# A change to a kernel

A Trainium2 kernel in raw Bass for eight cores. Each change is traced through the code before it is run; then its result is given, and at the end why.

## The inputs

From the reference program:

~~~python
kernel_name = 'mk_seq_preln_d1_jaxref_1024_4ea94b'
def setup_inputs(seed: int = 0):
    np.random.seed(seed)
    _w = jnp.asarray
    def _L0_attn_setup():
        import jax, jax.numpy as jnp
        import numpy as np
        B, T, D = (2, 2048, 1024)
        H = 16
        HD = D // H
        DL = 512
        NR = 64
        EPS = 1.1920929e-07
        def _rms_norm(x, w):
            ms = jnp.mean(jnp.square(x), axis=-1, keepdims=True)
            return x * jax.lax.rsqrt(ms + EPS) * w
        key = jax.random.key(seed)
        ks = jax.random.split(key, 10)
        s = 0.02
        return {'x': jax.random.normal(ks[0], (B, T, D), dtype=jnp.float32), 'W_DQ': jax.random.normal(ks[1], (DL, HD), dtype=jnp.float32) * s, 'W_UQ': jax.random.normal(ks[2], (HD, DL), dtype=jnp.float32) * s, 'W_DKV': jax.random.normal(ks[3], (2 * DL, HD), dtype=jnp.float32) * s, 'W_UKV': jax.random.normal(ks[4], (2 * HD, 2 * DL), dtype=jnp.float32) * s, 'W_QR': jax.random.normal(ks[5], (NR, HD), dtype=jnp.float32) * s, 'W_KR': jax.random.normal(ks[6], (NR, HD), dtype=jnp.float32) * s, 'W_O': jax.random.normal(ks[7], (HD, HD), dtype=jnp.float32) * s, 'q_norm_w': jnp.ones((HD,), dtype=jnp.float32), 'k_norm_w': jnp.ones((HD,), dtype=jnp.float32)}
    _L0_attn_in = _L0_attn_setup()
    def _L0_ffn_setup():
        import jax, jax.numpy as jnp
        import numpy as np
        N_EMBD = 1024
        N_STATE = 4096
        key = jax.random.key(seed)
        k_x, k_w1, k_b1, k_w2, k_b2 = jax.random.split(key, 5)
        x = jax.random.normal(k_x, (4, 2048, N_EMBD), dtype=jnp.float32)
        w1 = jax.random.normal(k_w1, (N_EMBD, N_STATE), dtype=jnp.float32) * (1.0 / np.sqrt(N_EMBD))
        b1 = jax.random.normal(k_b1, (N_STATE,), dtype=jnp.float32) * 0.02
        w2 = jax.random.normal(k_w2, (N_STATE, N_EMBD), dtype=jnp.float32) * (1.0 / np.sqrt(N_STATE))
        b2 = jax.random.normal(k_b2, (N_EMBD,), dtype=jnp.float32) * 0.02
        return {'x': x, 'w1': w1, 'b1': b1, 'w2': w2, 'b2': b2}
    _L0_ffn_in = _L0_ffn_setup()
    _d = {
        "L0_attn_x": _L0_attn_in["x"],
        "L0_attn_W_DQ": _L0_attn_in["W_DQ"],
        "L0_attn_W_UQ": _L0_attn_in["W_UQ"],
        "L0_attn_W_DKV": _L0_attn_in["W_DKV"],
        "L0_attn_W_UKV": _L0_attn_in["W_UKV"],
        "L0_attn_W_QR": _L0_attn_in["W_QR"],
        "L0_attn_W_KR": _L0_attn_in["W_KR"],
        "L0_attn_W_O": _L0_attn_in["W_O"],
        "L0_attn_q_norm_w": _L0_attn_in["q_norm_w"],
        "L0_attn_k_norm_w": _L0_attn_in["k_norm_w"],
        "L0_ffn_w1": _L0_ffn_in["w1"],
        "L0_ffn_b1": _L0_ffn_in["b1"],
        "L0_ffn_w2": _L0_ffn_in["w2"],
        "L0_ffn_b2": _L0_ffn_in["b2"],
    }
    _x0 = _d["L0_attn_x"]
    _d["L0_attn_x"] = jax.random.normal(jax.random.fold_in(jax.random.key(seed), 1), (32, 2048, 1024), dtype=_x0.dtype)
    del _x0
    return _d
~~~

## The kernel

This version passes the check below. Parts that the changes do not touch are left out, as marked.

~~~python
import numpy as np
import concourse.bass as bass
import concourse.mybir as mybir
from concourse.bass_utils import run_bass_kernel_spmd
from contextlib import ExitStack
F32 = mybir.dt.float32
BF16 = mybir.dt.bfloat16
AF = mybir.ActivationFunctionType
ALU = mybir.AluOpType
AX = mybir.AxisListType
B, T, D = 4, 2048, 1024
FF = 4096
H = 16
HD = 64
DL = 512
NFC = D // 128
NHC = FF // 128
NB = T // 512
NW = B * NB
NT = NW * 4
NPAIR = H // 2
NP = NW * NPAIR
NSLOT = NP * 4
LAG = 6
END = NSLOT + 26
LN_EPS = 1e-5
RMS_EPS = 1.1920929e-07
# ... lines 28 to 34 stand in the diff
    w, s = divmod(g, 32)
    b, qb = divmod(w, NB)
    return 32 * (b * 10 + qb * (qb + 1) // 2) + s * (qb + 1)
def first_slot(k):
    x = EVERY * (k + 1) + 28
    b, r = divmod(x, 10 * 32)
    qb = max(q for q in range(NB) if 16 * q * (q + 1) <= r)
    g = 32 * (NB * b + qb) + (r - 16 * qb * (qb + 1)) // (qb + 1)
# ... lines 43 to 53 stand in the diff
        m, part = divmod(gs - LAG, 4)
        nk = qb_of(m) + 1 if 0 <= m < NP else 0
        for i in range(max(ns, nk, 1)):
            if i < ns:
                yield "score", gs, i
            if i < nk:
                yield "block", m, part * nk + i
# ... lines 61 to 125 stand in the diff
    for kind, a, k in schedule():
        if kind == "context" and k == 4 * qb_of(a) + 3:
            done.append(a)
        if kind == "slot":
            ends[a] = done
# ... lines 131 to 133 left out
def tile_at(g, k):
    w, s = divmod(g, 32)
    tc, r = divmod(s - k, 5)
    if r == 0 and 0 <= tc < 4 and w + 1 < NW:
        yield (w + 1) * 4 + tc
def ffn_tile_at(g, k):
    for w in range(NW):
        start = first_slot(w) - 11 if w + 1 < NW else NSLOT + 11
        tc, r = divmod(g - start - k, 2)
        if r == 0 and 0 <= tc < 4:
            yield w, tc
def keys_at(g):
    w, s = divmod(g, 32)
    if 26 <= s < 30 and w + 1 < NW:
        yield w + 1, 2 * (s - 26)
def build_program():
    nc = bass.Bass("TRN2", target_bir_lowering=False)
    x_in = nc.dram_tensor("x", [B, T, D], F32, kind="ExternalInput").ap()
    wdq_d = nc.dram_tensor("WDQ", [DL, HD], F32, kind="ExternalInput").ap()
    wuq_d = nc.dram_tensor("WUQ", [HD, DL], F32, kind="ExternalInput").ap()
    wdkv_d = nc.dram_tensor("WDKV", [2 * DL, HD], F32, kind="ExternalInput").ap()
    wukv_d = nc.dram_tensor("WUKV", [2 * HD, 2 * DL], F32, kind="ExternalInput").ap()
    wqr_d = nc.dram_tensor("WQR", [HD, HD], F32, kind="ExternalInput").ap()
    wkr_d = nc.dram_tensor("WKR", [HD, HD], F32, kind="ExternalInput").ap()
    wo_d = nc.dram_tensor("WO", [HD, HD], F32, kind="ExternalInput").ap()
    qw_d = nc.dram_tensor("QNW", [HD], F32, kind="ExternalInput").ap()
    kw_d = nc.dram_tensor("KNW", [HD], F32, kind="ExternalInput").ap()
    w1_d = nc.dram_tensor("W1", [D, FF], F32, kind="ExternalInput").ap()
    b1_d = nc.dram_tensor("B1", [FF], F32, kind="ExternalInput").ap()
    w2_d = nc.dram_tensor("W2", [FF, D], F32, kind="ExternalInput").ap()
    b2_d = nc.dram_tensor("B2", [D], F32, kind="ExternalInput").ap()
    y_out = nc.dram_tensor("y", [B, T, D], F32, kind="ExternalOutput").ap()
    x2s = nc.dram_tensor("x2s", [B * T, D], F32, kind="Internal").ap()
# ... lines 167 to 173 stand in the diff
            return es.enter_context(nc.sbuf_tensor(name, shape, dt))
        def ps(name, shape, dt=F32):
            return es.enter_context(nc.psum_tensor(name, shape, dt))
        idlo = sb("idlo", [128, 128], BF16)
        idhi = sb("idhi", [128, 128], BF16)
        neg_q = sb("neg_q", [128, 128], BF16)
        neg_k = sb("neg_k", [128, 128], BF16)
        aux_w = sb("aux_w", [128, 128], BF16)
        ones_w = sb("ones_w", [128, HD], BF16)
        c_lneps = sb("c_lneps", [128, 1])
        c_rmseps = sb("c_rmseps", [128, 1])
        wqkv = sb("wqkv", [128, 192], BF16)
# ... lines 186 to 192 stand in the diff
        ps_pv = ps("ps_pv", [128, 512])
        ps_l = ps("ps_l", [128, 512])
        def sem(name):
            return nc.alloc_semaphore(name)
        def sems(name, k):
            return [nc.alloc_semaphore(f"{name}{i}") for i in range(k)]
        d_w = sem("d_w")
        po_chain = sem("po_chain")
        po_set = sem("po_set")
        pe_su = sem("pe_su")
        dv_su = sem("dv_su")
        d_wc = sem("d_wc")
        d_x = sems("d_x", 2)
        dv_bs = sem("dv_bs")
        dv_bn = sem("dv_bn")
        ac_lnv = sem("ac_lnv")
        ac_rstd = sem("ac_rstd")
        po_xh = sem("po_xh")
        d_xt = sems("d_xt", 2)
        d_x2l = sems("d_x2l", 2)
        dv_bs2 = sem("dv_bs2")
        dv_bn2 = sem("dv_bn2")
        ac_lnv2 = sem("ac_lnv2")
        ac_rstd2 = sem("ac_rstd2")
        po_x2h = sem("po_x2h")
        d_x2t = sems("d_x2t", 2)
        dv_ms = sem("dv_ms")
        ac_lnr = sem("ac_lnr")
        ac_rs = sem("ac_rs")
        po_xk = sem("po_xk")
        d_xq = sems("d_xq", 2)
        d_xk = sems("d_xk", 2)
        d_vs = sems("d_vs", 2)
        ac_vt = sem("ac_vt")
        ac_k3 = sem("ac_k3")
        d_ks = sems("d_ks", 2)
        d_kl = sems("d_kl", 3)
        d_vl = sems("d_vl", 2)
        pe_s = sem("pe_s")
        dv_s = sem("dv_s")
        dv_m8 = sem("dv_m8")
        dv_hi = sem("dv_hi")
        dv_lo = sem("dv_lo")
        d_mr = sems("d_mr", 2)
        pe_t = sem("pe_t")
        ac_ex = sem("ac_ex")
        pe_pv = sem("pe_pv")
        ac_ll = sem("ac_ll")
        ac_rl = sem("ac_rl")
        dv_cx = sem("dv_cx")
        d_cx = sems("d_cx", 2)
        d_xp = sems("d_xp", 3)
        po_res = sem("po_res")
        d_x2 = sems("d_x2", 3)
        d_ws = sems("d_ws", RING)
        pe_h = sem("pe_h")
# ... lines 249 to 258 stand in the diff
            id_f = tb("id_f", [128, 128])
            tri_q = tb("tri_q", [128, 128])
            tri_k = tb("tri_k", [128, 128])
            wdq_t = tb("wdq_t", [128, 4 * HD])
            wuq_t = tb("wuq_t", [HD, DL])
            wdkv_t = tb("wdkv_t", [128, 8 * HD])
            wukv_t = tb("wukv_t", [2 * HD, 2 * DL])
            wqr_t = tb("wqr_t", [HD, HD])
            wkr_t = tb("wkr_t", [HD, HD])
            wo_t = tb("wo_t", [HD, HD])
            wuqT = tb("wuqT", [128, 4 * HD])
            wukvT = tb("wukvT", [128, 8 * 2 * HD])
            wqrT = tb("wqrT", [HD, HD])
            woT = tb("woT", [HD, HD])
# ... lines 273 to 279 stand in the diff
            wv_t = tb("wv_t", [HD, HD])
            t1_t = tb("t1_t", [HD, HD])
        hT = sb("hT", [128, NHC * 512], BF16)
        with ExitStack() as att:
            def asb(name, shape, dt=BF16):
                return att.enter_context(nc.sbuf_tensor(name, shape, dt))
            xh = [asb(f"xh{i}", [128, D]) for i in range(2)]
            bst = [asb(f"bst{i}", [128, 12], F32) for i in range(2)]
            mv = [asb(f"mv{i}", [128, 2], F32) for i in range(2)]
            lnv = [asb(f"lnv{i}", [128, 1], F32) for i in range(2)]
            rstd = [asb(f"rstd{i}", [128, 1], F32) for i in range(2)]
            xl2 = [asb(f"xl2{i}", [128, D], F32) for i in range(2)]
            x2h = [asb(f"x2h{i}", [128, D]) for i in range(2)]
            bst2 = [asb(f"bst2{i}", [128, 12], F32) for i in range(2)]
            mv2 = [asb(f"mv2{i}", [128, 2], F32) for i in range(2)]
            lnv2 = [asb(f"lnv2{i}", [128, 1], F32) for i in range(2)]
# ... lines 296 to 304 stand in the diff
            qT = [asb(f"qT{i}", [128, NFC * 512]) for i in range(2)]
            xT = asb("xT", [128, NFC * 512])
            xkT = asb("xkT", [128, NFC * 512])
            xln = [asb(f"xln{i}", [128, D], F32) for i in range(2)]
            xq = asb("xq", [128, D])
            xk = asb("xk", [128, D])
            sq = asb("sq", [128, 2 * D])
            vtok = [asb(f"vtok{i}", [128, D]) for i in range(2)]
            kst = [asb(f"kst{i}", [128, 1024]) for i in range(2)]
            ms = asb("ms", [128, 32], F32)
            lnr = asb("lnr", [128, 32], F32)
            rs = asb("rs", [128, 32], F32)
            xp = [asb(f"xp{i}", [128, 512], F32) for i in range(3)]
            rl = asb("rl", [128, 512], F32)
            cx = [asb(f"cx{i}", [128, 512]) for i in range(2)]
            cxT = [asb(f"cxT{i}", [128, 512]) for i in range(2)]
            mcol = [asb(f"mcol{i}", [128, 32], F32) for i in range(2)]
            m8 = asb("m8", [128, 8], F32)
            mst = [asb(f"mst{i}", [128, 512]) for i in range(2)]
            mrow = [asb(f"mrow{i}", [128, 512]) for i in range(2)]
# ... lines 325 to 331 stand in the diff
            g.memset(tri_k[:], 0.0).then_inc(po_chain, 1)
            g.memset(aux_w[:], 0.0).then_inc(po_chain, 1)
            g.wait_ge(po_chain, 4)
            g.affine_select(out=id_f[:], in_=id_f[:], compare_op=ALU.not_equal,
                            fill=1.0, base=0, pattern=[[-1, 128]],
                            channel_multiplier=1).then_inc(po_set, 1)
            g.affine_select(out=tri_q[:], in_=tri_q[:], compare_op=ALU.is_ge,
                            fill=NEG_BIG, base=0, pattern=[[-1, 128]],
                            channel_multiplier=1).then_inc(po_set, 1)
            g.affine_select(out=tri_k[:], in_=tri_k[:], compare_op=ALU.is_ge,
                            fill=NEG_BIG, base=0, pattern=[[1, 128]],
                            channel_multiplier=-1).then_inc(po_set, 1)
            g.wait_ge(po_set, 3)
            g.memset(aux_w[0:2, :], -1.0).then_inc(po_set, 1)
            g.memset(aux_w[HD:HD + 2, :], -1.0).then_inc(po_set, 1)
            g.wait_ge(po_set, 5)
            g.memset(ones_w[:], 1.0).then_inc(po_set, 1)
            g.memset(c_lneps[:], LN_EPS).then_inc(po_set, 1)
            g.memset(c_rmseps[:], RMS_EPS).then_inc(po_set, 1)
            g.memset(idlo[:], 0.0).then_inc(po_set, 1)
            g.memset(idhi[:], 0.0).then_inc(po_set, 1)
            g.memset(neg_q[:], NEG_BIG).then_inc(po_set, 1)
# ... lines 354 to 359 stand in the diff
            def load_x(n):
                w, tc = divmod(n, 4)
                b, qb = divmod(w, NB)
                t0 = qb * 512 + tc * 128
                g.dma_start(out=xln[n % 2][:], in_=x_in[b, t0:t0 + 128, :]
                            ).then_inc(d_x[n % 2], 16)
            def load_k(n):
                w, p = divmod(n, NPAIR)
                b, qb = divmod(w, NB)
# ... lines 369 to 372 left out
                g.dma_start(out=k_sb[n % 3][:, 0:512 * (qb + 1)],
                            in_=k_s[b, p, :, 0:512 * (qb + 1)]).then_inc(d_kl[n % 3], 16)
            def load_v(n):
                w, p = divmod(n, NPAIR)
                b, qb = divmod(w, NB)
# ... lines 378 to 381 left out
                g.dma_start(out=v_sb[n % 2][:, 0:512 * (qb + 1)
                                            ].rearrange("p (t f) -> p t f", f=128),
                            in_=v_s[b, p, :, 0:4 * (qb + 1), :]
                            ).then_inc(d_vl[n % 2], 16)
            def load_xp(n):
                w, p = divmod(n, NPAIR)
                b, qb = divmod(w, NB)
                if n >= 3:
                    g.wait_ge(d_x2[n % 3], 16 * (n // 3))
                g.dma_start(out=xp[n % 3][:].rearrange("p (c f) -> p c f", f=128),
                            in_=x_in[b, qb * 512:(qb + 1) * 512, p * 128:(p + 1) * 128
                                     ].rearrange("(c k) f -> k c f", k=128)
                            ).then_inc(d_xp[n % 3], 16)
            def residual(n):
                w, p = divmod(n, NPAIR)
                g.wait_ge(d_cx[n % 2], 16 * (n // 2 + 1))
                g.wait_ge(d_xp[n % 3], 16 * (n // 3 + 1))
                g.tensor_tensor(out=xp[n % 3][:], in0=xp[n % 3][:], in1=cxT[n % 2][:],
                                op=ALU.add).then_inc(po_res, 1)
                g.wait_ge(po_res, n + 1)
                g.dma_start(out=x2s[w * 512:(w + 1) * 512, p * 128:(p + 1) * 128
# ... lines 403 to 405 left out
            def normalise(n):
# ... lines 407 to 411 left out
                g.tensor_scalar(out=xh[n % 2][:], in0=xln[n % 2][:], scalar1=mv[n % 2][:, 0:1],
                                scalar2=rstd[n % 2][:], op0=ALU.subtract, op1=ALU.mult
                                ).then_inc(po_xh, 1)
            def normalise2(j):
                g.wait_ge(d_x2l[j % 2], 16 * (j // 2 + 1))
                g.wait_ge(ac_rstd2, j + 1)
                if j >= 2:
                    g.wait_ge(d_x2t[j % 2], 16 * (j // 2))
# ... lines 420 to 443 stand in the diff
                n, qt = divmod(gs, 4)
                if 1 <= n <= NP and qt == 0:
                    load_xp(n - 1)
                if -1 <= n < NP - 1 and qt == 2:
                    load_k(n + 1)
                if 0 <= n < NP and qt == 3:
                    load_v(n)
                for nt in tile_at(gs, 1):
                    normalise(nt)
                    if nt + 2 < NT:
                        g.wait_ge(po_xh, nt + 1)
                        load_x(nt + 2)
                for wf, tc in ffn_tile_at(gs, 3):
                    normalise2(wf * 4 + tc)
                for nt in tile_at(gs, 9):
# ... lines 459 to 464 left out
                    g.tensor_tensor(out=xq[:].rearrange("p (h f) -> p h f", f=HD), in0=xh_h,
                                    in1=rs_h[:, :, 0:1].to_broadcast([128, H, HD]),
                                    op=ALU.mult)
                    g.tensor_tensor(out=xk[:].rearrange("p (h f) -> p h f", f=HD), in0=xh_h,
                                    in1=rs_h[:, :, 1:2].to_broadcast([128, H, HD]),
                                    op=ALU.mult).then_inc(po_xk, 1)
                for m in CTX_IN.get(gs - 2, ()):
                    residual(m)
                if -24 <= gs < -8:
                    j = gs + 24
                    if j < 8:
                        g.dma_start(out=w1_s[j].rearrange("p c h -> c p h"),
                                    in_=w1_d[:, j * 512:(j + 1) * 512
# ... lines 478 to 489 stand in the diff
            sy.dma_start(out=wuq_t[:], in_=wuq_d).then_inc(d_w, 16)
            sy.dma_start(out=wdkv_t[:].rearrange("p (c f) -> p c f", f=HD),
                         in_=wdkv_d.rearrange("(c p) f -> p c f", p=128)).then_inc(d_w, 16)
            sy.dma_start(out=wukv_t[:], in_=wukv_d).then_inc(d_w, 16)
            sy.dma_start(out=wqr_t[:], in_=wqr_d).then_inc(d_w, 16)
            sy.dma_start(out=wkr_t[:], in_=wkr_d).then_inc(d_w, 16)
            sy.dma_start(out=wo_t[:], in_=wo_d).then_inc(d_w, 16)
            sy.dma_start(out=qw_col[:], in_=qw_d.rearrange("(f o) -> f o", o=1)
                         ).then_inc(d_w, 16)
            sy.dma_start(out=kw_col[:], in_=kw_d.rearrange("(f o) -> f o", o=1)
# ... lines 500 to 507 stand in the diff
                sy.wait_ge(po_xh, n + 1)
                sy.dma_start_transpose(out=dst, in_=xh[n % 2][:]).then_inc(d_xt[n % 2], 16)
            def load_weights(c):
                if c >= 16 * NW:
                    return
                w, j = divmod(c, 16)
                if c == 0:
                    sy.wait_ge(d_wc, 16 * 16)
                if c >= RING:
                    sy.wait_ge(*consumed(c - RING))
# ... lines 518 to 546 stand in the diff
                n, qt = divmod(gs, 4)
                if gs == 24:
                    load_weights(0)
                    load_weights(1)
                if 1 <= n <= NP and qt == 0:
# ... lines 552 to 558 left out
                for m in CTX_IN.get(gs - 1, ()):
# ... lines 560 to 565 left out
                for nt in tile_at(gs, 2):
                    wn, tc = divmod(nt, 4)
# ... lines 568 to 570 left out
                for wf, tc in ffn_tile_at(gs, 0):
# ... lines 572 to 578 left out
                    sy.dma_start(out=xl2[j % 2][:], in_=x2s[j * 128:(j + 1) * 128, :]
                                 ).then_inc(d_x2l[j % 2], 16)
                for wf, tc in ffn_tile_at(gs, 4):
                    j = wf * 4 + tc
                    sy.wait_ge(po_x2h, j + 1)
                    if wf > 0 and tc == 0:
                        sy.wait_ge(pe_h, wf * NHC)
                    sy.dma_start_transpose(out=tile_of(x2T, tc), in_=x2h[j % 2][:]
                                           ).then_inc(d_x2t[j % 2], 16)
                for nt in tile_at(gs, 7):
                    wn, tc = divmod(nt, 4)
                    b, qb = divmod(wn, NB)
                    sy.wait_ge(ac_vt, 4 * nt + 4)
                    sy.dma_start(out=v_s[b, :, :, qb * 4 + tc, :].rearrange("r k f -> k r f"),
                                 in_=vtok[nt % 2][:].rearrange("p (r f) -> p r f", f=128)
                                 ).then_inc(d_vs[nt % 2], 16)
                for nt in tile_at(gs, 10):
                    wn, tc = divmod(nt, 4)
# ... lines 597 to 605 left out
                for wn, p in keys_at(gs):
                    b, qb = divmod(wn, NB)
                    i = p // 2
                    sy.wait_ge(ac_k3, 4 * wn + i + 1)
                    sy.dma_start(out=k_s[b, p:p + 2, :, qb * 512:(qb + 1) * 512
                                         ].rearrange("r k t -> k r t"),
                                 in_=kst[i % 2][:].rearrange("p (r t) -> p r t", t=512)
                                 ).then_inc(d_ks[i % 2], 16)
        def pe_program(t):
# ... lines 615 to 629 stand in the diff
            i.then_inc(pe_su, 1)
            t.wait_ge(dv_su, 2)
            for c in range(4):
                t.matmul(su_a[0:HD, 512:576], wuqT[:, c * HD:(c + 1) * HD], wdq_c[:, c, :],
                         start=(c == 0), stop=(c == 3))
            for c in range(4):
                t.matmul(su_a[0:HD, 576:640], wdq_c[:, c, :], wuqT[:, c * HD:(c + 1) * HD],
                         start=(c == 0), stop=(c == 3))
            for c in range(8):
                t.matmul(su_a[0:HD, 640:704], wukvT[:, c * 128:c * 128 + HD], wdkv_c[:, c, :],
                         start=(c == 0), stop=(c == 7))
            for c in range(8):
                t.matmul(su_a[0:HD, 704:768], wukvT[:, c * 128 + HD:(c + 1) * 128],
                         wdkv_c[:, c, :], start=(c == 0), stop=(c == 7))
            for c in range(8):
                i = t.matmul(su_a[0:HD, 768:832], wdkv_c[:, c, :],
                             wukvT[:, c * 128:c * 128 + HD], start=(c == 0), stop=(c == 7))
            i.then_inc(pe_su, 1)
            t.wait_ge(dv_su, 3)
            t.matmul(su_b[0:HD, 0:64], wqrT[:], qwwq[:], start=True, stop=True)
            t.matmul(su_b[0:HD, 64:128], wk_t[:], qkwwq[:], start=True, stop=True)
            t.matmul(su_b[0:HD, 128:192], wv_t[:], woT[:], start=True, stop=True
                     ).then_inc(pe_su, 1)
# ... lines 653 to 659 stand in the diff
                    t.wait_ge(*taken)
                return ps_t
            def score_unit(gs, ci):
                n, qt = divmod(gs, 4)
                w, p = divmod(n, NPAIR)
                qb = w % NB
                u = units_before(gs) + ci
                wd = min(512, 128 * (4 * qb + qt + 1) - ci * 512)
# ... lines 668 to 674 left out
                for hi in range(2):
                    r0 = hi * HD
                    i = t.matmul(ps_s[:, hi * 512:hi * 512 + wd],
                                 qT[w % 2][r0:r0 + HD, p * 512 + qt * 128:p * 512 + (qt + 1) * 128],
                                 k_sb[n % 3][r0:r0 + HD, ci * 512:ci * 512 + wd],
                                 start=True, stop=ci < qb)
                if ci == qb:
                    for hi in range(2):
                        r0 = hi * HD
                        t.matmul(ps_s[:, hi * 512 + wd - 128:hi * 512 + wd], idlo[r0:r0 + HD, :],
                                 neg_q[r0:r0 + HD, :], start=False, stop=False)
                    for hi in range(2):
                        r0 = hi * HD
                        i = t.matmul(ps_s[:, hi * 512 + wd - 64:hi * 512 + wd],
                                     idhi[r0:r0 + HD, :], neg_q[r0:r0 + HD, 0:HD],
                                     start=False, stop=True)
                i.then_inc(pe_s, 1)
            def key_block(m, kb):
                w, p = divmod(m, NPAIR)
                qb = w % NB
                q0 = max(0, kb - 4 * qb) * 128
# ... lines 696 to 698 left out
                for hi in range(2):
                    r0 = hi * HD
                    t.matmul(bank[:, hi * 512 + q0:(hi + 1) * 512], aux_w[r0:r0 + HD, :],
                             mrow[m % 2][r0:r0 + HD, q0:512], start=True, stop=False)
                for hi in range(2):
                    r0 = hi * HD
                    i = t.matmul(bank[:, hi * 512 + q0:(hi + 1) * 512],
                                 k_sb[m % 3][r0:r0 + HD, kb * 128:(kb + 1) * 128],
                                 qT[w % 2][r0:r0 + HD, p * 512 + q0:(p + 1) * 512],
                                 start=False, stop=kb < 4 * qb)
                if kb >= 4 * qb:
                    for hi in range(2):
                        r0 = hi * HD
# ... lines 712 to 714 left out
                    for hi in range(2):
                        r0 = hi * HD
# ... lines 717 to 720 left out
            def context(m, kb):
                qb = qb_of(m)
                last = 4 * qb + 3
                q0 = max(0, kb - 4 * qb) * 128
# ... lines 725 to 740 left out
            def project(nt, r):
                wn, tc = divmod(nt, 4)
# ... lines 743 to 745 left out
                for j in range(2):
                    c0 = (2 * r + j) * 512 + tc * 128
                    for hi in range(2):
                        r0 = hi * HD
                        i = t.matmul(bank[:, hi * 512 + j * 192:hi * 512 + (j + 1) * 192],
                                     xT[r0:r0 + HD, c0:c0 + 128],
                                     wqkv[r0:r0 + HD, :], start=True, stop=True)
# ... lines 753 to 765 left out
            def first_layer(w, hc):
                k = w * NHC + hc
                c = 16 * w + hc // 4
                bank = (ps_f, ps_t)[hc % 4 // 2][:, hc % 2 * 512:(hc % 2 + 1) * 512]
                if hc == 0:
# ... lines 771 to 777 stand in the diff
                    ring_bank()
                if hc >= 4:
                    t.wait_ge(ac_h, k - 3)
                wv = wst[c % RING][:].rearrange("p (c h) -> p c h", h=512)
                for fc in range(NFC):
                    i = t.matmul(bank, wv[:, fc, hc % 4 * 128:(hc % 4 + 1) * 128],
                                 x2T[:, fc * 512:(fc + 1) * 512],
# ... lines 785 to 805 stand in the diff
                    score_unit(a, k)
                elif kind == "block":
                    key_block(a, k)
                    taken = ac_ex, units_before(4 * a) + k + 1
                elif kind == "context":
                    context(a, k)
                elif kind == "first":
                    first_layer(a, k)
                    taken = ac_h, a * NHC + k + 1
                elif kind == "second":
                    second_layer(a, k)
                elif kind == "slot":
# ... lines 818 to 823 left out
                        taken = ac_k3, 4 * wn + p0 // 2 + 1
        def dve_program(v):
            su_a, su_b = ps_t, ps_f
            v.wait_ge(pe_su, 1)
# ... lines 828 to 839 stand in the diff
                            scalar2=kw_col[:], op0=ALU.mult, op1=ALU.mult)
            v.tensor_copy(wk_t[:], su_a[0:HD, 640:704])
            v.tensor_copy(wv_t[:], su_a[0:HD, 704:768])
            for r0 in (0, HD):
                v.tensor_copy(wqkv[r0:r0 + HD, 0:64], su_a[0:HD, 576:640])
                i = v.tensor_copy(wqkv[r0:r0 + HD, 64:128], su_a[0:HD, 768:832])
            i.then_inc(dv_su, 1)
            v.wait_ge(pe_su, 4)
            v.wait_ge(po_set, POSET)
            v.tensor_copy(t1_t[:], su_b[0:HD, 0:64])
            for r0 in (0, HD):
                v.tensor_copy(idlo[r0:r0 + HD, 0:HD], id_f[r0:r0 + HD, r0:r0 + HD])
                v.tensor_copy(idhi[r0:r0 + HD, HD:128], id_f[r0:r0 + HD, r0:r0 + HD])
                v.tensor_copy(neg_q[r0:r0 + HD, 0:HD], tri_q[r0:r0 + HD, r0:r0 + HD])
                v.tensor_copy(neg_k[r0:r0 + HD, HD:128], tri_k[r0:r0 + HD, r0:r0 + HD])
                v.tensor_scalar(out=a_bd[r0:r0 + HD, r0:r0 + HD], in0=su_b[0:HD, 64:128],
                                scalar1=0.125, scalar2=None, op0=ALU.mult)
                i = v.tensor_copy(wqkv[r0:r0 + HD, 128:192], su_b[0:HD, 128:192])
            i.then_inc(dv_su, 1)
            v.wait_ge(pe_su, 5)
# ... lines 860 to 865 stand in the diff
                    v.wait_ge(dv_bn, n - 1)
                for half in range(2):
                    i = v.bn_stats(out=bst[n % 2][:, half * 6:half * 6 + 6],
                                   in_=x[:, half * 512:(half + 1) * 512])
# ... lines 870 to 874 left out
            def ln_stats2(j):
# ... lines 876 to 878 left out
                for half in range(2):
                    i = v.bn_stats(out=bst2[j % 2][:, half * 6:half * 6 + 6],
                                   in_=xl2[j % 2][:, half * 512:(half + 1) * 512])
# ... lines 882 to 894 left out
            def split_max(m):
# ... lines 896 to 901 left out
                v.tensor_tensor(out=st[:, :, 1], in0=m8[:], in1=st[:, :, 0], op=ALU.subtract
# ... lines 903 to 910 left out
            for kind, a, k in schedule():
                if kind == "score":
                    n, qt = divmod(a, 4)
# ... lines 914 to 925 left out
                    if summed is not None:
                        divide(summed)
                        summed = None
                elif kind == "context":
                    if k == 0 and summed is not None:
# ... lines 931 to 934 left out
                elif kind == "slot":
                    if summed is not None:
# ... lines 937 to 946 left out
                        ln_stats2(wf * 4 + tc)
                    for nt in tile_at(a, 7):
                        v.wait_ge(ac_vt, 4 * nt + 4)
                        if nt > 0:
# ... lines 951 to 965 stand in the diff
                if n == 0:
                    a.wait_ge(po_set, POSET)
                if n >= 2:
                    a.wait_ge(po_xh, n - 1)
# ... lines 970 to 1032 left out
            for kind, b, k in schedule():
# ... lines 1034 to 1052 left out
                elif kind == "first":
                    bank = (ps_f, ps_t)[k % 4 // 2]
                    c0 = k % 2 * 512
                    a.wait_ge(pe_h, b * NHC + k + 1)
                    if k == 0 and b > 0:
                        a.wait_ge(pe_y, 8 * b)
                    a.activation(out=hT[:, k * 512:(k + 1) * 512], in_=bank[:, c0:c0 + 512],
                                 func=AF.Gelu, bias=b1col[:, k:k + 1]).then_inc(ac_h, 1)
# ... lines 1061 to 1092 left out
~~~

## The check

Each version is built for the chip and then run in the instruction-level simulator with its race detector on. The run must end, and the outputs must be finite and agree with the reference within bounds. A version can fail by a data race, a semaphore race, a deadlock, NaN or inf, wrong values, a read of memory that it has not written, or a refusal by the build. The simulator fills memory that was never written with NaN and refuses most reads of bytes that still belong to an earlier tile.

## Change 1, to the kernel above

~~~diff
--- before.py
+++ after.py
@@ -28,7 +28,7 @@
 NEG_BIG = -1e30
 RING = 3
 EVERY = 80
-FILL = 0.82
+FILL = 0.87
 def qb_of(n):
     return (n // NPAIR) % NB
 def units_before(g):
@@ -43,11 +43,9 @@
     return max(g, 32 * (k + 1) + 22)
 def schedule():
     late = []
-    turns = []
-    to_fetch = []
-    to_finish = []
     first = 0
     q = 64
+    evict = None
     credit = 0.0
     for gs in range(-32, END):
         ns = qb_of(gs // 4) + 1 if 0 <= gs < NSLOT else 0
@@ -61,65 +59,44 @@
                 late.append((m, part * nk + i))
             if len(late) > 1 or (late and nk == 0):
                 yield ("context",) + late.pop(0)
-            if turns:
-                yield ("turn",) + turns.pop(0)
-            if to_finish and to_finish[0] is None:
-                to_finish.pop(0)
-            elif to_finish:
-                yield ("finish",) + to_finish.pop(0)
-            if to_fetch:
-                yield ("fetch",) + to_fetch[0]
-                if not to_finish:
-                    to_finish += [None, None]
-                to_finish.append(to_fetch.pop(0))
-            if q < 64:
-                credit += FILL
-                while credit >= 1 and q < 64:
-                    yield "second", first - 1, q
-                    credit -= 1
-                    q += 1
-                    if q % 8 == 0:
-                        turns.append((first - 1, q // 8 - 1))
-                    if q == 64 and first < NW - 1:
-                        to_fetch += [(first - 1, tc) for tc in range(4)]
+            credit = min(credit + FILL, 1.9)
+            if evict is not None:
+                yield ("evict",) + evict
+                evict = None
+            elif q < 64 and credit >= 1:
+                yield "second", first - 1, q
+                credit -= 1
+                q += 1
+                if q % 16 == 0:
+                    evict = first - 1, q // 16 - 1
         yield "slot", gs, 0
         if first < NW - 1 and gs == first_slot(first):
-            while q < 64:
+            while q < 64 or evict is not None:
+                if evict is not None:
+                    yield ("evict",) + evict
+                    evict = None
+                    continue
                 yield "second", first - 1, q
                 q += 1
-                if q % 8 == 0:
-                    turns.append((first - 1, q // 8 - 1))
-                if q == 64:
-                    to_fetch += [(first - 1, tc) for tc in range(4)]
+                if q % 16 == 0:
+                    evict = first - 1, q // 16 - 1
             for hc in range(NHC):
                 yield "first", first, hc
             first += 1
             q = 0
-    for e in turns:
-        yield ("turn",) + e
+    if evict is not None:
+        yield ("evict",) + evict
     while q < 64:
         yield "second", first - 1, q
         q += 1
-        if q % 8 == 0:
-            yield "turn", first - 1, q // 8 - 1
+        if q % 16 == 0:
+            yield "evict", first - 1, q // 16 - 1
     for hc in range(NHC):
         yield "first", first, hc
-        if hc % 4 == 1 and hc < 16:
-            yield "fetch", first - 1, hc // 4
-        if hc % 4 == 3 and hc < 16:
-            yield "finish", first - 1, hc // 4
     for q in range(64):
-        if q % 8 == 2 and q > 8:
-            yield "turn", first, q // 8 - 1
         yield "second", first, q
-        if q == 60:
-            yield "fetch", first, 0
-            yield "fetch", first, 1
-    yield "turn", first, 7
-    for tc in range(4):
-        yield "finish", first, tc
-        if tc < 2:
-            yield "fetch", first, tc + 2
+        if q % 16 == 15:
+            yield "evict", first, q // 16
 def context_slots():
     ends = {}
     done = []
@@ -167,7 +144,7 @@
     k_s = nc.dram_tensor("k_s", [B, NPAIR, 128, T], BF16, kind="Internal").ap()
     v_s = nc.dram_tensor("v_s", [B, NPAIR, 128, 16, 128], BF16, kind="Internal").ap()
     w1_s = nc.dram_tensor("w1_s", [8, 128, NFC, 512], BF16, kind="Internal").ap()
-    w2_s = nc.dram_tensor("w2_s", [8, 128, NHC, 128], BF16, kind="Internal").ap()
+    w2_s = nc.dram_tensor("w2_s", [8, 128, 16, 256], BF16, kind="Internal").ap()
     es = ExitStack()
     with es:
         def sb(name, shape, dt=F32):
@@ -186,7 +163,8 @@
         a_bd = sb("a_bd", [128, 128], BF16)
         b_bd = sb("b_bd", [128, 128], BF16)
         b1col = sb("b1col", [128, NHC])
-        b2col = sb("b2col", [128, 8])
+        bias_w = sb("bias_w", [128, 128], BF16)
+        b2r = sb("b2r", [128, D], BF16)
         ps_s = ps("ps_s", [128, 1024])
         ps_t = ps("ps_t", [128, 1024])
         ps_f = ps("ps_f", [128, 1024])
@@ -249,10 +227,8 @@
         ac_h = sem("ac_h")
         pe_y = sem("pe_y")
         dv_y = sem("dv_y")
-        d_yt = sems("d_yt", 2)
-        d_xr = sems("d_xr", 2)
-        po_fin = sem("po_fin")
-        d_o = sems("d_o", 2)
+        d_xr = sems("d_xr", 4)
+        d_o = sems("d_o", 4)
         with ExitStack() as su:
             def tb(name, shape, dt=F32):
                 return su.enter_context(nc.sbuf_tensor(name, shape, dt))
@@ -273,7 +249,8 @@
             qw_col = tb("qw_col", [HD, 1])
             kw_col = tb("kw_col", [HD, 1])
             b1_raw = tb("b1_raw", [NHC, 128])
-            b2_raw = tb("b2_raw", [8, 128])
+            b2_raw = tb("b2_raw", [128, D])
+            b2_hi = tb("b2_hi", [128, D], BF16)
             qwwq = tb("qwwq", [HD, HD])
             qkwwq = tb("qkwwq", [HD, HD])
             wk_t = tb("wk_t", [HD, HD])
@@ -296,9 +273,7 @@
             rstd2 = [asb(f"rstd2{i}", [128, 1], F32) for i in range(2)]
             x2T = asb("x2T", [128, NFC * 512])
             wst = [asb(f"wst{i}", [128, 4096]) for i in range(RING)]
-            yst = [asb(f"yst{i}", [128, 512]) for i in range(2)]
-            ytok = asb("ytok", [128, 4 * D])
-            xr = [asb(f"xr{i}", [128, D], F32) for i in range(2)]
+            xr = [asb(f"xr{i}", [128, D], F32) for i in range(4)]
             k_sb = [asb(f"k_sb{i}", [128, T]) for i in range(3)]
             v_sb = [asb(f"v_sb{i}", [128, T]) for i in range(2)]
             p_t = [asb(f"p_t{i}", [128, 1024]) for i in range(4)]
@@ -325,7 +300,7 @@
         def consumed(c):
             w, j = divmod(c, 16)
             return (pe_h, 32 * w + 4 * j + 4) if j < 8 else (pe_y, 8 * w + j - 7)
-        POSET = 15
+        POSET = 21
         def pool_program(g):
             g.memset(id_f[:], 0.0).then_inc(po_chain, 1)
             g.memset(tri_q[:], 0.0).then_inc(po_chain, 1)
@@ -354,6 +329,12 @@
             g.memset(neg_k[:], NEG_BIG).then_inc(po_set, 1)
             g.memset(a_bd[:], 0.0).then_inc(po_set, 1)
             g.memset(b_bd[:], 0.0).then_inc(po_set, 1)
+            g.memset(b2r[:], 0.0).then_inc(po_set, 1)
+            g.memset(bias_w[:], 0.0).then_inc(po_set, 1)
+            g.wait_ge(po_set, 16)
+            for r in range(4):
+                g.memset(bias_w[32 * r:32 * r + 1, :], 1.0).then_inc(po_set, 1)
+            g.wait_ge(po_set, 20)
             for i in range(2):
                 z = g.memset(mst[i][:], 0.0)
             z.then_inc(po_set, 1)
@@ -420,24 +401,9 @@
                 g.tensor_scalar(out=x2h[j % 2][:], in0=xl2[j % 2][:], scalar1=mv2[j % 2][:, 0:1],
                                 scalar2=rstd2[j % 2][:], op0=ALU.subtract, op1=ALU.mult
                                 ).then_inc(po_x2h, 1)
-            def finish(w, tc):
-                j = w * 4 + tc
-                b, qb = divmod(w, NB)
-                t0 = qb * 512 + tc * 128
-                g.wait_ge(d_xr[j % 2], 16 * (j // 2 + 1))
-                for i in range(2):
-                    g.wait_ge(d_yt[i], 16 * 4 * (w + 1))
-                g.tensor_tensor(out=xr[j % 2][:], in0=xr[j % 2][:],
-                                in1=ytok[:, tc * D:(tc + 1) * D], op=ALU.add
-                                ).then_inc(po_fin, 1)
-                g.wait_ge(po_fin, j + 1)
-                g.dma_start(out=y_out[b, t0:t0 + 128, :], in_=xr[j % 2][:]
-                            ).then_inc(d_o[j % 2], 16)
             load_x(0)
             load_x(1)
             for kind, gs, k in schedule():
-                if kind == "finish":
-                    finish(gs, k)
                 if kind != "slot":
                     continue
                 w, s = divmod(gs, 32)
@@ -478,12 +444,14 @@
                                              ].rearrange("(c p) h -> c p h", p=128)
                                     ).then_inc(d_wc, 16)
                     else:
+                        qr, half = divmod(j - 8, 2)
                         g.dma_start(out=w2_s[j - 8].rearrange("p c e -> c p e"),
-                                    in_=w2_d[:, (j - 8) * 128:(j - 7) * 128
+                                    in_=w2_d[half * 2048:(half + 1) * 2048,
+                                             qr * 256:(qr + 1) * 256
                                              ].rearrange("(c p) e -> c p e", p=128)
                                     ).then_inc(d_wc, 16)
-            for i in range(2):
-                g.wait_ge(d_o[i], 16 * NT // 2)
+            for i in range(4):
+                g.wait_ge(d_o[i], 16 * NW)
         def sync_program(sy):
             sy.dma_start(out=wdq_t[:].rearrange("p (c f) -> p c f", f=HD),
                          in_=wdq_d.rearrange("(c p) f -> p c f", p=128)).then_inc(d_w, 16)
@@ -500,8 +468,9 @@
                          ).then_inc(d_w, 16)
             sy.dma_start(out=b1_raw[:], in_=b1_d.rearrange("(c p) -> c p", p=128)
                          ).then_inc(d_w, 16)
-            sy.dma_start(out=b2_raw[:], in_=b2_d.rearrange("(c p) -> c p", p=128)
-                         ).then_inc(d_w, 16)
+            for r in range(4):
+                sy.dma_start(out=b2_raw[32 * r:32 * r + 1, :],
+                             in_=b2_d.rearrange("(o f) -> o f", o=1)).then_inc(d_w, 16)
             def tile_of(dst, tc):
                 return dst[:].rearrange("p (c q) -> p c q", q=512)[:, :, tc * 128:(tc + 1) * 128]
             def x_transpose(n, dst):
@@ -518,29 +487,29 @@
                 src = w1_s[j] if j < 8 else w2_s[j - 8]
                 sy.dma_start(out=wst[c % RING][:], in_=src.rearrange("p c e -> p (c e)")
                              ).then_inc(d_ws[c % RING], 16)
-            def turn(w, oc):
-                k = w * 8 + oc
-                sy.wait_ge(dv_y, k + 1)
-                if oc == 0 and w > 0:
-                    sy.wait_ge(po_fin, 4 * w)
-                sy.dma_start_transpose(
-                    out=ytok[:].rearrange("p (c e) -> p c e", e=D)[:, :, oc * 128:(oc + 1) * 128],
-                    in_=yst[k % 2][:]).then_inc(d_yt[k % 2], 16)
-            def fetch(w, tc):
-                j = w * 4 + tc
-                if j >= 2:
-                    sy.wait_ge(d_o[j % 2], 16 * (j // 2))
-                sy.dma_start(out=xr[j % 2][:], in_=x2s[j * 128:(j + 1) * 128, :]
-                             ).then_inc(d_xr[j % 2], 16)
+            def fetch(w, qr):
+                if w > 0:
+                    sy.wait_ge(d_o[qr], 16 * w)
+                sy.dma_start(out=xr[qr][:].rearrange("p (c f) -> p c f", f=256),
+                             in_=x2s[w * 512:(w + 1) * 512, qr * 256:(qr + 1) * 256
+                                     ].rearrange("(c p) f -> p c f", p=128)
+                             ).then_inc(d_xr[qr], 16)
+            def store(w, qr):
+                b, qb = divmod(w, NB)
+                sy.wait_ge(dv_y, 4 * w + qr + 1)
+                sy.dma_start(out=y_out[b, qb * 512:(qb + 1) * 512, qr * 256:(qr + 1) * 256
+                                       ].rearrange("(c p) f -> p c f", p=128),
+                             in_=xr[qr][:].rearrange("p (c f) -> p c f", f=256)
+                             ).then_inc(d_o[qr], 16)
             for kind, gs, k in schedule():
                 if kind == "first" and k % 4 == 1:
                     load_weights(16 * gs + k // 4 - 1 + RING)
                 if kind == "second" and k % 8 == 2:
                     load_weights(16 * gs + 8 + k // 8 - 1 + RING)
-                if kind == "turn":
-                    turn(gs, k)
-                if kind == "fetch":
-                    fetch(gs, k)
+                if kind == "evict":
+                    store(gs, k)
+                if kind == "first" and k >= 28:
+                    fetch(gs, k - 28)
                 if kind != "slot":
                     continue
                 w, s = divmod(gs, 32)
@@ -615,15 +584,15 @@
             su_a, su_b = ps_t, ps_f
             wdq_c = wdq_t[:].rearrange("p (c f) -> p c f", f=HD)
             wdkv_c = wdkv_t[:].rearrange("p (c f) -> p c f", f=HD)
-            t.wait_ge(d_w, 11 * 16)
+            t.wait_ge(d_w, 14 * 16)
             t.wait_ge(po_set, POSET)
             for c in range(4):
                 t.transpose(su_a[:, c * HD:(c + 1) * HD],
                             wuq_t[:, c * 128:(c + 1) * 128], id_f[0:HD, 0:HD])
             t.transpose(su_a[0:HD, 256:320], wqr_t[:], id_f[0:HD, 0:HD])
             t.transpose(su_a[0:HD, 320:384], wo_t[:], id_f[0:HD, 0:HD])
-            t.transpose(su_a[:, 384:384 + NHC], b1_raw[:], id_f[0:NHC, 0:NHC])
-            t.transpose(su_a[:, 448:456], b2_raw[:], id_f[0:8, 0:8]).then_inc(pe_su, 1)
+            t.transpose(su_a[:, 384:384 + NHC], b1_raw[:], id_f[0:NHC, 0:NHC]
+                        ).then_inc(pe_su, 1)
             for c in range(8):
                 i = t.transpose(su_b[:, c * 128:(c + 1) * 128],
                                 wukv_t[:, c * 128:(c + 1) * 128], id_f[:])
@@ -653,7 +622,7 @@
             t.wait_ge(dv_su, 4)
             t.matmul(su_b[0:HD, 512:576], wkr_t[:], t1_t[:], start=True, stop=True
                      ).then_inc(pe_su, 1)
-            t.wait_ge(dv_su, 5)
+            t.wait_ge(dv_su, 7)
             taken = None
             def ring_bank():
                 if taken is not None:
@@ -771,7 +740,7 @@
                     for i in range(2):
                         t.wait_ge(d_x2t[i], 16 * (2 * w + 2))
                     if w > 0:
-                        t.wait_ge(dv_y, 8 * w)
+                        t.wait_ge(dv_y, 4 * w)
                 if hc % 4 == 0:
                     t.wait_ge(d_ws[c % RING], 16 * (c // RING + 1))
                 if hc == 2:
@@ -785,21 +754,29 @@
                                  start=(fc == 0), stop=(fc == NFC - 1))
                 i.then_inc(pe_h, 1)
             def second_layer(w, q):
-                oc, part = divmod(q, 8)
-                k = w * 8 + oc
-                c = 16 * w + 8 + oc
+                qr, part = divmod(q, 16)
+                c = 16 * w + 8 + q // 8
+                if q == 0:
+                    t.wait_ge(ac_h, (w + 1) * NHC)
+                if q % 8 == 0:
+                    t.wait_ge(d_ws[c % RING], 16 * (c // RING + 1))
                 if part == 0:
-                    t.wait_ge(d_ws[c % RING], 16 * (c // RING + 1))
-                    if oc < 2:
-                        t.wait_ge(ac_h, (w + 1) * NHC)
-                    else:
-                        t.wait_ge(dv_y, k - 1)
-                for kc in range(part * 4, part * 4 + 4):
-                    i = t.matmul(ps_f[:, oc % 2 * 512:(oc % 2 + 1) * 512],
-                                 wst[c % RING][:, kc * 128:(kc + 1) * 128],
-                                 hT[:, kc * 512:(kc + 1) * 512],
-                                 start=(kc == 0), stop=(kc == NHC - 1))
-                if part == 7:
+                    if qr > 0:
+                        t.wait_ge(dv_y, 4 * w + qr)
+                    for j in range(2):
+                        r0 = j * HD
+                        t.matmul(ps_f[:, j * 512:(j + 1) * 512], bias_w[r0:r0 + HD, :],
+                                 b2r[r0:r0 + HD, qr * 256:(qr + 1) * 256
+                                     ].rearrange("p (o f) -> p o f", o=1
+                                                 ).to_broadcast([HD, 2, 256]),
+                                 start=True, stop=False)
+                for kc in (2 * part, 2 * part + 1):
+                    for tc in range(4):
+                        i = t.matmul(ps_f[:, tc * 256:(tc + 1) * 256],
+                                     hT[:, kc * 512 + tc * 128:kc * 512 + (tc + 1) * 128],
+                                     wst[c % RING][:, kc % 16 * 256:(kc % 16 + 1) * 256],
+                                     start=False, stop=(kc == NHC - 1 and tc % 2 == 1))
+                if part % 8 == 7:
                     i.then_inc(pe_y, 1)
             for kind, a, k in schedule():
                 if kind == "score":
@@ -828,12 +805,11 @@
             v.tensor_copy(wuqT[:], su_a[:, 0:256])
             v.tensor_copy(wqrT[:], su_a[0:HD, 256:320])
             v.tensor_copy(woT[:], su_a[0:HD, 320:384])
-            v.tensor_copy(b1col[:], su_a[:, 384:384 + NHC])
-            v.tensor_copy(b2col[:], su_a[:, 448:456]).then_inc(dv_su, 1)
+            v.tensor_copy(b1col[:], su_a[:, 384:384 + NHC]).then_inc(dv_su, 1)
             v.wait_ge(pe_su, 2)
             v.tensor_copy(wukvT[:], su_b[:, :]).then_inc(dv_su, 1)
             v.wait_ge(pe_su, 3)
-            v.wait_ge(d_w, 11 * 16)
+            v.wait_ge(d_w, 14 * 16)
             v.tensor_scalar(out=qwwq[:], in0=su_a[0:HD, 512:576], scalar1=qw_col[:],
                             scalar2=None, op0=ALU.mult)
             v.tensor_scalar(out=qkwwq[:], in0=su_a[0:HD, 512:576], scalar1=qw_col[:],
@@ -860,6 +836,15 @@
             for r0 in (0, HD):
                 i = v.tensor_scalar(out=b_bd[r0:r0 + HD, r0:r0 + HD], in0=su_b[0:HD, 512:576],
                                     scalar1=0.125, scalar2=None, op0=ALU.mult)
+            i.then_inc(dv_su, 1)
+            for r0 in (32, 96):
+                i = v.tensor_copy(b2_hi[r0:r0 + 1, :], b2_raw[r0:r0 + 1, :])
+            i.then_inc(dv_su, 1)
+            v.wait_ge(dv_su, 6)
+            for r0 in (0, HD):
+                v.tensor_copy(b2r[r0:r0 + 1, :], b2_raw[r0:r0 + 1, :])
+                i = v.tensor_tensor(out=b2r[r0 + 32:r0 + 33, :], in0=b2_raw[r0 + 32:r0 + 33, :],
+                                    in1=b2_hi[r0 + 32:r0 + 33, :], op=ALU.subtract)
             i.then_inc(dv_su, 1)
             def ln_stats(n, x):
                 if n >= 2:
@@ -951,15 +936,14 @@
                             v.wait_ge(ac_lnr, nt)
                         v.tensor_reduce(out=ms[:], in_=sq[:].rearrange("p (h f) -> p h f", f=HD),
                                         axis=AX.X, op=ALU.add).then_inc(dv_ms, 1)
-                elif kind == "second" and k % 8 == 7:
-                    oc = k // 8
-                    y = a * 8 + oc
-                    v.wait_ge(pe_y, y + 1)
-                    if y >= 2:
-                        v.wait_ge(d_yt[y % 2], 16 * (y // 2))
-                    v.tensor_scalar(out=yst[y % 2][:], in0=ps_f[:, oc % 2 * 512:(oc % 2 + 1) * 512],
-                                    scalar1=b2col[:, oc:oc + 1], scalar2=None, op0=ALU.add
-                                    ).then_inc(dv_y, 1)
+                elif kind == "evict":
+                    v.wait_ge(pe_y, 8 * a + 2 * k + 2)
+                    v.wait_ge(d_xr[k], 16 * (a + 1))
+                    for j in range(2):
+                        i = v.tensor_tensor(out=xr[k][:, j * 512:(j + 1) * 512],
+                                            in0=ps_f[:, j * 512:(j + 1) * 512],
+                                            in1=xr[k][:, j * 512:(j + 1) * 512], op=ALU.add)
+                    i.then_inc(dv_y, 1)
         def act_program(a):
             def ln_rstd(n):
                 a.wait_ge(dv_bn, n + 1)
~~~

### Trace

1. The diff, hunk by hunk.
- `FILL` 0.87. Schedule: "turn", "fetch", "finish" go; "evict" follows each 16 "second" events.
- `w2_s` becomes [8,128,16,256]. `b2col` gives way to `bias_w`, `b2r`.
- Semaphores: `d_yt`, `po_fin` go; `d_xr`, `d_o` grow to four.
- Setup tiles: `b2_raw` [128,1024] fp32, `b2_hi`. `yst`, `ytok` go; `xr` has four tiles.
- `POSET` 21, six new memsets. Pool `finish` goes. New `w2_s` cast DMA, new final waits.
- SP: four `b2_raw` loads, new `fetch` and `store`.
- PE: `d_w` 14·16, `dv_su` 7, `dv_y` 4w, new `second_layer` on both banks of `ps_f`.
- DVE: bias split, "evict" block.

2. Setup counts. `po_set`: 3 selects, 2 `aux_w` memsets, 9 memsets to `b_bd` give 14; the old 15 included `mst`. Now `b2r` and `bias_w` make 16, which `g.wait_ge(po_set, 16)` meets before the four row memsets; these make 20, and `mst` 21. `d_w`: ten other loads plus four gives 14. `dv_su`: 1 on `b1col`, 2, 3, 4, 5 on `b_bd`, 6 on `b2_hi`, 7 on `b2r`. PE waits for 7. All three totals agree with their waits.

3. New names and first reads. `b2_raw` is written on partitions 0, 32, 64, 96; DVE reads exactly those, after `v.wait_ge(d_w, 14 * 16)`. `b2_hi` is written on 32 and 96 and read there after `v.wait_ge(dv_su, 6)`, the semaphore a same-engine read-after-write needs. The subtract's two inputs start on the same partition. `b2r` is zeroed by Pool, and DVE writes it after `v.wait_ge(po_set, POSET)`. Rows 0 and 64 hold bf16(b2), rows 32 and 96 the remainder. `bias_w` has ones on those rows, so each 64-row half sums high and low parts.

4. Do the larger setup tiles spill past `hT` into a tile written early? They are freed before `hT` is allocated. Their sum per partition is about 25,150 bytes, with `b2_raw` 4,096 and `b2_hi` 2,048; `hT` is 32,768. The first write of `hT` is the Gelu after `pe_h`, and PE stands behind `dv_su` 7, which follows the last read of both tiles. The overlap stays ordered.

5. SBUF. Added: 256 + 2,048 + 8,192. Removed: 32 + 2,048 + 8,192. Net +224 bytes. The printed tiles sum to about 206,400 bytes against about 208 KiB, about 6 KiB free.

6. Weight layout. Chunk j−8 = 2·qr + half holds rows half·2048 + c·128 + p and columns qr·256 onward. PE uses chunk `q // 8`. q=0: chunk 0, kc 0,1. q=8: chunk 1, kc 16,17, columns `kc % 16` = 0,1, rows 2048 onward. q=63: chunk 7 (qr 3, half 1), kc 30,31. `pe_y` rises at part 7 and 15, eight times a window, after the last use of each chunk. So `consumed` (8w + j − 7) and ACT's `a.wait_ge(pe_y, 8 * b)` keep their meaning.

7. PSUM accumulation. At part 0, `start=True` writes 512 columns of bank j on 128 partitions: stationary [64,128], moving [64,2,256]. Row tile 0 goes to bank 0 and row tile 64 to bank 1, so the two never share a bank. The Trainium skill (PSUM — Partial Sum Buffer) states that a first matmul clears the bits of its bank and sets those it writes, and that later matmuls add where the bit is set. Every column is set, and no second `start` falls in either bank until the next quarter. tc 0,1 add in bank 0, tc 2,3 in bank 1, and `stop` sits on the last matmul of each bank. The following matmuls span all 128 rows and complete in program order. On a zero step in the moving operand the Trainium skill does not say; the partition dimension stays first and 512 columns fit one bank.

8. Can PE write `ps_f` while DVE reads it? DVE waits `pe_y` ≥ 8a + 2k + 2: for (0,0) 2, the increment of q=15; for (15,3) 128, the last. `dv_y` becomes 4w + qr + 1 on the second add, and the DVE queue is strict FIFO. PE at part 0 of qr=1 waits `4 * w + qr` = 1 in window 0, the evict of qr 0. For qr=0 it waits `ac_h` (w+1)·32, past all Gelu reads. `first_layer` waits `dv_y` 4w, all four evicts of w−1. Each reuse has its wait.

9. `xr` cycle. `fetch` lays out column c·256 + f as token c·128 + p, feature qr·256 + f, the same as `ps_f[:, tc * 256:(tc + 1) * 256]`. Fetch(w,qr) is issued at "first" k = 28 + qr. DVE waits `d_xr[k]` 16(a+1); `store` waits `dv_y` 4w + qr + 1; the next fetch waits `d_o[qr]` 16w. One DMA is in flight per semaphore. Sixteen stores per quarter give 256 = `16 * NW`, Pool's final wait.

10. Is `x2s` complete at the fetch? At k=25, SP's `load_weights` waits `consumed(16w+5)`, `pe_h` ≥ 32w + 24. PE passed `d_x2t` 16(2w+2) at hc=0, which follows `po_x2h` and `d_x2l` for all four row tiles of w. The `xl2` loads read the same bytes; their waits on `d_x2` are left out and unchanged. The fetch inherits that order.

11. Schedule. `evict` is set only in the branch where it was None and is yielded before the next "second". At `first_slot` the loop `while q < 64 or evict is not None` drains both, so store(w−1,3) precedes fetch(w,3) in SP's program. First trip: q=64, no evict, straight to "first". After the slot loop any evict of window 14 still pending would be flushed, then window 15 runs with an evict after q = 15, 31, 47, 63. Every new wait (PE on `dv_y`, SP on `dv_y`, DVE on `pe_y` and `d_xr`, SP on `d_o`) names an increment at the same or an earlier event. The deferred work of ACT and DVE in "score" and "context" is left out.

12. Removed waits. Pool's `d_xr`, `d_yt`, `po_fin`, SP's `po_fin` and DVE's `d_yt` guarded `yst`, `ytok` and the old `xr` use only; the first two tiles are gone and step 9 covers `xr`. The remaining transposes all come from SP.

13. Weighing. Counts, layouts and reuse orders close on printed lines, and no fault follows from them. The riskiest new access is the bias matmul's `start=True` into both banks of `ps_f` right after the evict reads them, closed by `t.wait_ge(dv_y, 4 * w + qr)`. The remaining doubt is the broadcast moving operand and the tighter PE–DVE coupling beside unprinted lines. The version is expected to pass.

Verdict before the run: it passes the check (chance of passing: 75 in 100).

### Result

The version passed the check. It also gave the right result on a Trainium2 chip.

## Why change 1 passed

A near version failed with a data race:

~~~text
RaceCondition: Serialization hazard (Pool instruction with Q7 core 0 writing SBUF partitions 32-47 then Pool instruction with Q7 core 2 writing SBUF partitions 32-47): the earlier instruction is Pool instruction #26 and engine Pool is only synchronized with Pool instructions through #24 when the current instruction issues; two Q7 cores both reading, or both writing, the same 16 SBUF partitions at the same time can corrupt data and hang the Pool engine (seen on trn2 hardware). Make the Pool engine wait for the earlier instruction's completion before it issues the current one.
Earlier instruction:
[cut]
~~~

From that version to this one:

~~~diff
--- before.py
+++ after.py
@@ -335,4 +335,5 @@
             for r in range(4):
                 g.memset(bias_w[32 * r:32 * r + 1, :], 1.0).then_inc(po_set, 1)
+            g.wait_ge(po_set, 20)
             for i in range(2):
                 z = g.memset(mst[i][:], 0.0)
@@ -763,8 +764,10 @@
                     if qr > 0:
                         t.wait_ge(dv_y, 4 * w + qr)
-                    for tc in (0, 2, 1, 3):
-                        r0 = tc // 2 * HD
-                        t.matmul(ps_f[:, tc * 256:(tc + 1) * 256], bias_w[r0:r0 + HD, :],
-                                 b2r[r0:r0 + HD, qr * 256:(qr + 1) * 256],
+                    for j in range(2):
+                        r0 = j * HD
+                        t.matmul(ps_f[:, j * 512:(j + 1) * 512], bias_w[r0:r0 + HD, :],
+                                 b2r[r0:r0 + HD, qr * 256:(qr + 1) * 256
+                                     ].rearrange("p (o f) -> p o f", o=1
+                                                 ).to_broadcast([HD, 2, 256]),
                                  start=True, stop=False)
                 for kc in (2 * part, 2 * part + 1):
@@ -773,5 +776,5 @@
                                      hT[:, kc * 512 + tc * 128:kc * 512 + (tc + 1) * 128],
                                      wst[c % RING][:, kc % 16 * 256:(kc % 16 + 1) * 256],
-                                     start=False, stop=(kc == NHC - 1))
+                                     start=False, stop=(kc == NHC - 1 and tc % 2 == 1))
                 if part % 8 == 7:
                     i.then_inc(pe_y, 1)
@@ -835,5 +838,7 @@
                                     scalar1=0.125, scalar2=None, op0=ALU.mult)
             i.then_inc(dv_su, 1)
-            v.tensor_copy(b2_hi[:], b2_raw[:]).then_inc(dv_su, 1)
+            for r0 in (32, 96):
+                i = v.tensor_copy(b2_hi[r0:r0 + 1, :], b2_raw[r0:r0 + 1, :])
+            i.then_inc(dv_su, 1)
             v.wait_ge(dv_su, 6)
             for r0 in (0, HD):
~~~

The exposed place was Pool's setup. `g.memset(bias_w[32 * r:32 * r + 1, :], 1.0)` has one-partition operands starting at 0, 32, 64 and 96. Q7 cores are counted from the operand's start partition, so core 0 writes partition 32 at r=1. The first memset after that loop, `g.memset(mst[i][:], 0.0)`, starts at 0, so core 2 writes partitions 32-47.

The message states the rule: two cores writing the same 16 partitions at once can corrupt data and hang Pool, so the later instruction must wait for the earlier one's completion. The Trainium skill (GPSIMD Engine Reference) adds that consecutive Pool instructions are no barrier between cores.

In the printed order the r=1 memset is the second memset after `g.wait_ge(po_set, 16)`, as #26 is the second after #24, which matches "synchronized ... through #24". The current instruction is cut from the message; the r=2 and r=3 memsets write partitions 64 and 96, so the first later Pool write in which core 2 covers partitions 32-47 is the `mst[0]` memset. The near version had no wait there. This version has `g.wait_ge(po_set, 20)`: 14 earlier increments, 2 for `b2r` and `bias_w`, 4 for the rows. The old code guarded the same pattern with `g.wait_ge(po_set, 5)` after `aux_w[HD:HD + 2, :]`.

The reuse of `ps_f` after an evict is held by `t.wait_ge(dv_y, 4 * w + qr)` and `t.wait_ge(dv_y, 4 * w)`.

The trace in hindsight. Steps 7 to 9 held: one `start=True` per bank and a wait on each reuse of `ps_f` and `xr`. Step 2 counted `po_set` to 16, 20 and 21 correctly, but it never named `g.wait_ge(po_set, 20)` or the core hazard, the risk that the near version's run exposed. The result settles two doubts: the `to_broadcast` moving operand builds and gave right values on the chip, and the PE–DVE coupling did not deadlock. Step 10 rested on left-out `d_x2` waits, step 11 on left-out ACT and DVE lines.

To carry over. When a change adds Pool writes whose operand starts at a partition other than 0, work out which Q7 core writes each 16-partition group in that instruction and in every earlier or later Pool write that no wait on the earlier one's completion separates from it. Where two different cores cover the same group, check for a wait on the earlier instruction's completion, even if the tiles differ.
